# A change to a kernel

A Trainium2 kernel in raw Bass for eight cores. Each change is traced through the code before it is run; then its result is given, and at the end why.

## The inputs

From the reference program:

~~~python
kernel_name = 'mk_conv_seq_d2_conv_nchw64_r2_8c1685'
~~~

The reference program's inputs, by name, type and shape, before any split over the cores:

~~~text
x: float32 [32, 32, 32, 32]
L0_conv_pe_g: float32 [32]
L0_conv_pe_b: float32 [32]
L0_conv_norm1_g: float32 [2, 32]
L0_conv_norm1_b: float32 [2, 32]
L0_conv_qkv_w: float32 [2, 32, 96]
L0_conv_qkv_b: float32 [2, 96]
L0_conv_proj_w: float32 [2, 32, 32]
L0_conv_proj_b: float32 [2, 32]
L0_conv_rpb: float32 [2, 225, 8]
L0_conv_norm2_g: float32 [2, 32]
L0_conv_norm2_b: float32 [2, 32]
L0_conv_fc1_w: float32 [2, 32, 64]
L0_conv_fc1_b: float32 [2, 64]
L0_conv_fc2_w: float32 [2, 64, 32]
L0_conv_fc2_b: float32 [2, 32]
L1_conv_Wg: float32 [16, 32]
L1_conv_bg: float32 [16]
L1_conv_Wz: float32 [32, 16]
L1_conv_bz: float32 [32]
~~~

## The kernel

This version passes the check below. Parts that the changes do not touch are left out, as marked.

~~~python
import itertools
from contextlib import ExitStack
import numpy as np
import concourse.bass as bass
from concourse import mybir
F32 = mybir.dt.float32
F32R = mybir.dt.float32r
ACT = mybir.ActivationFunctionType
ALU = mybir.AluOpType
AX_X = mybir.AxisListType.X
P = 128
CORES = 8
C, SIDE = 32, 32
QUAD = P // C
IMGS = QUAD
TOK = SIDE * SIDE
WS, SHIFT, NH = 8, 4, 8
HD = C // NH
WTOK = WS * WS
SCALE = HD ** -0.5
HID = 2 * C
CI = C // 2
EPS = 1e-5
HALF = 512
HALVES = TOK // HALF
UNITS0 = (SIDE // WS) * (SIDE // (2 * WS))
GCOL = 32
def shape_constants():
# ... lines 29 to 42 left out
    cols["onehot"] = np.tile(np.eye(WTOK, dtype=f), (2, 2))
# ... lines 44 to 63 left out
    for t, differ in enumerate((dx, dy, dx | dy)):
        mask[:, t] = np.tile(np.where(differ, f(-100), f(0)), (2, 1))
# ... lines 66 to 70 left out
    cols["den"] = np.tile(p[:, None] % 32 == CI, (1, C)).astype(f)
    return beside(cols)
def beside(cols):
    at, spans = 0, {}
    for name, a in cols.items():
        spans[name] = (at, at + a.shape[1])
        at += a.shape[1]
    return np.concatenate(list(cols.values()), 1), spans
def window_pairs():
    y, x = np.divmod(np.arange(WTOK), WS)
    return (y[:, None] - y[None] + WS - 1) * (2 * WS - 1) + x[:, None] - x[None] + WS - 1
def lay_out(w):
    f = np.float32
    def images(a):
        return np.tile(a.reshape(C, -1), (QUAD, 1))
    cols = {"pe_g": images(w["pe_g"]), "pe_b": images(w["pe_b"])}
    for b in range(2):
        for name, key, at in (("n1g", "norm1_g", 0), ("n1b", "norm1_b", 0), ("n2g", "norm2_g", 0), ("n2b", "norm2_b", 0),
                              ("qb", "qkv_b", 0), ("kb", "qkv_b", C), ("vb", "qkv_b", 2 * C), ("pb", "proj_b", 0),
                              ("f2b", "fc2_b", 0), ("f1b0_", "fc1_b", 0), ("f1b1_", "fc1_b", C)):
# ... lines 91 to 110 left out
def build(nc, x, consts, spans, weights, places, biases, out):
    ctx = ExitStack()
    with ctx:
        def sb(name, shape, dt=F32, where=ctx):
            return where.enter_context(nc.sbuf_tensor(name, shape, dt))
        def sem(name):
            return ctx.enter_context(nc.semaphore(name))
        ps = ctx.enter_context(nc.psum_tensor("ps", [P, 8, HALF], F32))
# ... lines 119 to 121 left out
        def const(name):
            return cst[:, spans[name][0]:spans[name][1]]
# ... lines 124 to 127 left out
        def v(name):
            return wts[:, places[name][0]:places[name][1]]
# ... lines 130 to 142 left out
        def fold(blk, c):
            return folds[:, blk, c:c + 1]
# ... lines 145 to 152 left out
        hi4 = sb("hi4", [P, TOK], F32R)
        lo4 = sb("lo4", [P, TOK], F32R)
        lop = sb("lop", [P, QUAD, TOK], F32R)
        rop = sb("rop", [P, QUAD, TOK], F32R)
        m16 = sb("m16", [P, 2, 8, 2])
        m8 = sb("m8", [P, 2, 4])
        cr = sb("cr", [4, 2, P], F32R)
        ys = sb("ys", [P, 2, HALF])
        nd2 = sb("nd2", [P, 2, 2 * P])
        rcp = sb("rcp", [P, 2, P])
        tmp = sb("tmp", [P, 2, P])
        res = sb("res", [P, 2, P // SIDE, SIDE])
        sq = sb("sq", [P, HALVES, HALF])
        sd = sb("sd", [P, HALVES, P])
        rs = sb("rs", [P, HALVES, P])
        warm = sb("warm", [P, 16])
        ge = sb("ge", [P, 2, 2, HALF])
        qm = sb("qm", [P, 2, 4, 2, WTOK], F32R)
        kbx = sb("kbx", [P, 2, 4, NH, WTOK], F32R)
        kd = sb("kd", [P, 2, 4, 2, WTOK])
        qx = sb("qx", [P, 2, 4, NH, WTOK])
        ind = sb("ind", [64, 4, P], F32R)
        vx = sb("vx", [P, 2, 4, NH, 32])
        hn = sb("hn", [P, TOK])
        hs = sb("hs", [P, 2, P])
        q32 = sb("q32", [P, 2, 2, WTOK])
        k32 = sb("k32", [P, 2, 2, WTOK])
        mxx = sb("mxx", [64, 2, NH, WTOK], F32R)
        mneg = sb("mneg", [P, 2, 32])
        ex = sb("ex", [P, 2, 4, HALF])
        e3 = ex[:].rearrange("p b t n -> p (b t) n")
        nd = sb("nd", [P, 2, 4, WTOK])
        rden = sb("rden", [P, 2, 4, WTOK])
# ... lines 186 to 195 left out
        (s_cen, s_kept, s_sq, s_var, s_sd, s_rstd, s_bc, s_norm, s_aff, s_f1, s_gelu, s_f2, s_mres) = [
            [sem(f"s_{n}{h}") for h in range(HALVES)]
            for n in "cen kept sq var sd rstd bc norm aff f1 gelu f2 mres".split()]
        (a_hs, a_qk, a_v, a_q32, a_k32, a_qm, a_kb, a_kd, a_qx, a_vx, a_mx, a_red, a_mt, a_mxx, a_s, a_exp,
         a_pv, a_nd, a_den, a_rden, a_ots, a_pr, a_res, a_kbd) = [sem("a_" + n) for n in (
             "hs qk v q32 k32 qm kb kd qx vx mx red mt mxx s exp pv nd den rden ots pr res kbd".split())]
        (n_hi, n_lo, n_mx, n_red, n_m8, n_mt, n_cr, n_g, n_gv, n_s, n_exp, n_pv, n_y, n_z, n_nd, n_rcp, n_tmp,
         n_res, n_zero) = [sem("n_" + n) for n in (
             "hi lo mx red m8 mt cr g gv s exp pv y z nd rcp tmp res zero".split())]
        n_ops = [sem(f"n_ops{i}") for i in range(QUAD)]
        n_c = [sem(f"n_c{u}") for u in range(HALVES * IMGS)]
        n_first = [sem(f"n_first{n}") for n in range(2)]
        n_xq = [sem(f"n_xq{u}") for u in range(HALVES * IMGS)]
        n_out = [sem(f"n_out{n}") for n in range(2)]
        def after(eng, signal, count):
            if count > 0:
                eng.wait_ge(signal, count)
        def units(n, body):
            for i in range(n):
                body(i // 2, i % 2, lambda off: 0 <= i + off < n)
        varsel = const("varsel")
        spread = const("spread").rearrange("p (t n) -> p t n", t=QUAD)
        def half_cols(t, h):
            return t[:, h * HALF:(h + 1) * HALF]
        def turned(h):
            first = h * HALF + SHIFT * SIDE
            count = min(HALF, TOK - first)
            return [(first, count, 0)] + [(0, HALF - count, count)] * (count < HALF)
        def token_half(n, h):
            return turned(h) if n == 4 else [(h * HALF, HALF, 0)]
        def norm_banks(n, h):
            if h == 0 and n in (2, 4):
                return 1, 1, 1
            if (n, h) == (3, 1):
                return 6, 1, 1
            return 2 * h, 2 * h + 1, 4 + h
        def pcen(n, h):
            return ps[:, norm_banks(n, h)[0], :]
        def pvar(n, h):
            return ps[:, norm_banks(n, h)[1], 0:P]
        def pbc(n, h):
            return ps[:, norm_banks(n, h)[2], :]
        def centred(pe, n, h, src):
            for first, count, to in token_half(n, h):
                mm = nc.tensor.matmul(pcen(n, h)[:, to:to + count], centre, src[:, first:first + count], start=True, stop=True)
            mm.then_inc(s_cen[h], 1)
        def variances(pe, n, h):
            pe.wait_ge(s_sq[h], n + 1)
            for t in range(QUAD):
                mm = nc.tensor.matmul(pvar(n, h)[C * t:C * t + C], varsel, sq[:, h, t * P:(t + 1) * P],
                                      start=True, stop=True)
            mm.then_inc(s_var[h], 1)
        def factors(pe, n, h):
            pe.wait_ge(s_rstd[h], n + 1)
            for t in range(QUAD):
                mm = nc.tensor.matmul(pbc(n, h)[:, t * P:(t + 1) * P], spread[:, t], rs[:, h], start=True, stop=True)
            mm.then_inc(s_bc[h], 1)
        def keep_clock(bank, n):
            for _ in range(n):
                nc.tensor.matmul(ps[:, bank, 0:P], centre, centre, start=True, stop=True)
        def squares(act, n, h):
            act.wait_ge(s_cen[h], n + 1)
            nc.scalar.activation(sq[:, h], pcen(n, h), ACT.Square).then_inc(s_sq[h], 1)
        def deviations(act, n, h):
            act.wait_ge(s_var[h], n + 1)
            nc.scalar.activation(sd[:, h], pvar(n, h), ACT.Sqrt, bias=const("eps")).then_inc(s_sd[h], 1)
        def kept(act, n, h, dst):
            act.wait_ge(s_cen[h], n + 1)
            nc.scalar.activation(half_cols(dst, h), pcen(n, h), ACT.Copy).then_inc(s_kept[h], 1)
        def invert(dve, n, h):
            dve.wait_ge(s_sd[h], n + 1)
            nc.vector.reciprocal(rs[:, h], sd[:, h]).then_inc(s_rstd[h], 1)
        def normalised(dve, n, h, dst):
            dve.wait_ge(s_bc[h], n + 1)
            dve.wait_ge(s_kept[h], n + 1)
            nc.vector.tensor_tensor(half_cols(dst, h), half_cols(dst, h), pbc(n, h), ALU.mult).then_inc(s_norm[h], 1)
        def embedded(dve, h):
            dve.wait_ge(s_norm[h], 1)
            nc.vector.tensor_scalar(half_cols(xa, h), half_cols(xa, h), v("pe_g"), v("pe_b"),
                                    ALU.mult, ALU.add).then_inc(s_aff[h], 1)
        loads = itertools.count()
        def table(func):
            n = next(loads)
            nc.scalar.activation(warm[:, n:n + 1], const("eps"), func)
        def expand(pe, blk, h):
            pe.wait_ge(s_norm[h], 2 * blk + 3)
            for f in range(2):
                nc.tensor.matmul(ps[:, 2 * h + f, :], w1[:, blk, f].rearrange("p a b -> p (a b)"),
                                 half_cols(hn, h), start=True, stop=True).then_inc(s_f1[h], 1)
        def gelu(act, blk, h, f):
            act.wait_ge(s_f1[h], 2 * blk + f + 1)
            nc.scalar.activation(ge[:, h, f, :], ps[:, 2 * h + f, :], ACT.Gelu,
                                 bias=fold(blk, 4 + f)).then_inc(s_gelu[h], 1)
        def contract(pe, blk, h):
            pe.wait_ge(s_gelu[h], 2 * blk + 2)
            for f in range(2):
                mm = nc.tensor.matmul(ps[:, 4 + h, :], w2[:, blk, f].rearrange("p a b -> p (a b)"), ge[:, h, f, :],
                                      start=(f == 0), stop=(f == 1))
            mm.then_inc(s_f2[h], 1)
        def mlp_residual(dve, blk, h):
            dve.wait_ge(s_f2[h], blk + 1)
            bank = ps[:, 4 + h, :]
            if blk == 1:
                for first, count, to in turned(h):
                    own = xb[:, first:first + count]
                    op = nc.vector.scalar_tensor_tensor(own, bank[:, to:to + count], v("f2b1"), own, ALU.add, ALU.add)
                op.then_inc(s_mres[h], 1)
                return
            bank, from_rows, to_rows = [t.rearrange("p (y x) -> p y x", x=SIDE) for t in (bank, half_cols(xa, h), half_cols(xb, h))]
            for x0, x1, tx in ((SHIFT, SIDE, 0), (0, SHIFT, SIDE - SHIFT)):
                op = nc.vector.scalar_tensor_tensor(to_rows[:, :, tx:tx + x1 - x0], bank[:, :, x0:x1], v("f2b0"),
                                                    from_rows[:, :, x0:x1], ALU.add, ALU.add)
            op.then_inc(s_mres[h], 1)
        def strip(blk, it):
            if blk == 0:
                return [(0, WS, WS * it)]
            if it < SIDE // WS - 1:
                return [(0, WS, WS * it + SHIFT)]
            return [(0, SHIFT, SIDE - SHIFT), (SHIFT, SHIFT, 0)]
# ... lines 315 to 321 left out
        def bias_loads(u):
            return 16 * ((2, 2) if u < UNITS0 else (4, 6) if u < 2 * UNITS0 - 2 else (6, 10))[u % 2]
        def bias_query_loads(u):
            return 16 * ((0, 0) if u < UNITS0 else (2, 4) if u < 2 * UNITS0 - 2 else (4, 8))[u % 2]
        def pairs(tile, b, a):
            return tile[:, b].rearrange("p (w a) x n -> p w a x n", a=2)[:, :, a]
        def half_of(blk, u):
            return (u % UNITS0 // 2) // 2 if blk == 0 else min(u % UNITS0 // 2, 1)
        def att_tensor(pe, u0, n, mlp, ahead, src):
            blk = u0 // n
            def values(u, b, queries):
                pe.wait_ge(a_hs, u + 1)
                pe.wait_ge(a_q32, queries)
                after(pe, a_vx, u)
                for w in range(2):
                    for j in range(2):
                        mm = nc.tensor.matmul(ps[64 * j:64 * j + 64, 0, P + 64 * w:P + 64 * w + 64],
                                              hs[:, b, 64 * w:64 * w + 64], wv[:, u // UNITS0, j].rearrange("p a c -> p (a c)"),
                                              start=True, stop=True)
                mm.then_inc(a_v, 1)
            def queries_keys(u, b):
                pe.wait_ge(a_hs, u + 1)
                after(pe, a_q32, u)
                after(pe, a_k32, u)
                after(pe, a_vx, u - 1)
                nc.tensor.matmul(ps[:, 0, 0:P], wq[:, u // UNITS0].rearrange("p i c -> p (i c)"), hs[:, b, :], start=True, stop=True)
                nc.tensor.matmul(ps[:, 1, 0:P], wk[:, u // UNITS0].rearrange("p i c -> p (i c)"), hs[:, b, :],
                                 start=True, stop=True).then_inc(a_qk, 1)
            def max_scores(u, b, t):
                if t == 0:
                    pe.wait_ge(a_qm, u + 1)
                    pe.wait_ge(a_kb, u + 1)
                    after(pe, s_biask[b], bias_query_loads(u))
                after(pe, a_red, 4 * u + t - 1)
                nc.tensor.matmul(ps[:, 2 + t % 2, :], qm[:, b, t].rearrange("p j n -> p (j n)"),
                                 kbx[:, b, t].rearrange("p h m -> p (h m)"), start=True, stop=True).then_inc(a_mx, 1)
            def max_rows(u, b):
                pe.wait_ge(a_red, 4 * u + 4)
                after(pe, a_res, u - 2)
                after(pe, a_rden, u - 1)
                for j in range(2):
                    mm = nc.tensor.matmul(ps[32 * j:32 * j + 32, 7, 0:64], mneg[:, b, :],
                                          ident[:, 64 * j:64 * j + 64], start=True, stop=True)
                mm.then_inc(a_mt, 1)
            def exp_scores(u, b, t):
# ... lines 367 to 376 left out
                nc.tensor.matmul(o, ind[:, t], mxx[:, b].rearrange("p h n -> p (h n)"),
                                 start=False, stop=True).then_inc(a_s, 1)
            def sums(u, b):
                pe.wait_ge(a_exp, 4 * u + 4)
                pe.wait_ge(a_vx, u + 1)
                after(pe, a_nd, u)
                for t in range(4):
                    for e in range(2):
                        for g in range(4):
                            h = 2 * g + e
                            mm = nc.tensor.matmul(ps[32 * g:32 * g + 32, 6, 64 * t:64 * t + 64], vx[:, b, t, h, :],
                                                  ex[:, b, t, WTOK * h:WTOK * h + WTOK], start=(e == 0), stop=(e == 1))
                mm.then_inc(a_pv, 1)
            def denominators(u, b):
                pe.wait_ge(a_nd, u + 1)
                after(pe, a_res, u)
                nc.tensor.matmul(pdn, const("shift"), nd[:, b].rearrange("p t n -> p (t n)"),
                                 start=True, stop=True).then_inc(a_den, 1)
            def project(u, b, later):
                pe.wait_ge(a_ots, u + 1)
                if later:
                    pe.wait_ge(a_mxx, u + 3)
                for a in range(2):
                    mm = nc.tensor.matmul(ppr[64 * a:64 * a + 64], wp[:, u // UNITS0].rearrange("p j c -> p (j c)"),
                                          ots[:, b].rearrange("p (w a) n -> p w a n", a=2)[:, :, a], start=True, stop=True)
                mm.then_inc(a_pr, 1)
# ... lines 403 to 473 left out
        def att_scalar(act, u0, n, mlp, ahead):
            blk = u0 // n
            def queries(u, b):
                act.wait_ge(a_qk, u + 1)
                after(act, a_qm, u - 1)
                after(act, a_qx, u - 1)
                nc.scalar.activation(q32[:, b], pq, ACT.Identity, bias=fold(u // UNITS0, 0)).then_inc(a_q32, 1)
            def max_queries(u, b):
                act.wait_ge(a_q32, u + 1)
                after(act, a_mx, 4 * u - 4)
                for a in range(2):
                    for j in range(2):
                        r = slice(64 * a + C * j, 64 * a + C * j + C)
                        op = nc.scalar.activation(pairs(qm, b, a)[r, :, j], q32[r, b], ACT.Copy)
                op.then_inc(a_qm, 1)
            def exp_keys(u, b):
                act.wait_ge(a_k32, u + 1)
                after(act, a_s, 4 * u - 4)
                for a in range(2):
                    for j in range(2):
                        r = slice(64 * a + C * j, 64 * a + C * j + C)
                        op = nc.scalar.activation(pairs(kd, b, a)[r, :, j], k32[r, b], ACT.Copy)
                op.then_inc(a_kd, 1)
            def exps(u, b, t):
                after(act, a_pv, u - 1)
                act.wait_ge(a_s, 4 * u + t + 1)
                nc.scalar.activation(ex[:, b, t, :], ps[:, 4 + t % 2, :], ACT.Exp).then_inc(a_exp, 1)
            def values(u, b):
                act.wait_ge(a_v, u + 1)
# ... lines 503 to 511 left out
            def sums_copy(u, b):
                act.wait_ge(a_pv, u + 1)
                after(act, a_ots, u - 1)
                nc.scalar.activation(nd[:, b].rearrange("p t n -> p (t n)"), po, ACT.Copy).then_inc(a_nd, 1)
# ... lines 516 to 558 left out
        def att_vector(dve, u0, n, tokens, mlp, ahead):
            rows = tokens[:].rearrange("p (y x) -> p y x", x=SIDE)
            blk = u0 // n
            def keys(u, b):
                dve.wait_ge(a_qk, u + 1)
                after(dve, a_kd, u - 1)
                after(dve, a_kb, u - 1)
                nc.vector.tensor_scalar(k32[:, b], pk, fold(u // UNITS0, 1), None, ALU.add).then_inc(a_k32, 1)
            def spread(u, b, a):
                if a == 0:
                    dve.wait_ge(a_q32, u + 1)
                    after(dve, a_s, 4 * u - 4)
                r = slice(64 * a, 64 * a + 64)
                op = nc.vector.tensor_tensor(
                    pairs(qx, b, a)[r], q32[r, b].unsqueeze(2).broadcast_to([64, 2, NH, WTOK]),
                    head8[r].unsqueeze(1).unsqueeze(3).broadcast_to([64, 2, NH, WTOK]), ALU.mult)
                if a == 1:
                    op.then_inc(a_qx, 1)
            def first_keys(u):
                dve.wait_ge(a_k32, u + 1)
                after(dve, a_mx, 4 * u)
                r = slice(64, P)
                nc.vector.tensor_tensor(
                    pairs(kbx, 0, 1)[r], k32[r, 0].unsqueeze(2).broadcast_to([64, 2, NH, WTOK]),
                    head8[r].unsqueeze(1).unsqueeze(3).broadcast_to([64, 2, NH, WTOK]), ALU.mult).then_inc(a_kbd, 1)
            def maxima(u, b, t):
                if t == 0:
                    after(dve, a_mt, u - 1)
                dve.wait_ge(a_mx, 4 * u + t + 1)
                nc.vector.tensor_reduce(mneg[:, b, NH * t:NH * t + NH],
                                        ps[:, 2 + t % 2, :].rearrange("p (h m) -> p h m", h=NH), AX_X, ALU.max,
                                        negate=True).then_inc(a_red, 1)
            def max_spread(u, b):
                dve.wait_ge(a_mt, u + 1)
                after(dve, a_s, 4 * u - 4)
                nc.vector.tensor_tensor(mxx[:, b], pmt.unsqueeze(1).broadcast_to([64, NH, WTOK]),
                                        const("hsel")[0:64].unsqueeze(2).broadcast_to([64, NH, WTOK]),
                                        ALU.mult).then_inc(a_mxx, 1)
            def reciprocals(u, b):
                dve.wait_ge(a_den, u + 1)
                after(dve, a_ots, u - 1)
                nc.vector.reciprocal(rden[:, b].rearrange("p t n -> p (t n)"), pdn).then_inc(a_rden, 1)
            def residual(u, b, it):
                dve.wait_ge(a_pr, u + 1)
                for w in range(2):
                    window = ppr[:, w, :].rearrange("p (r s) -> p r s", s=WS)
                    for r, count, y in strip(blk, it):
                        at = rows[:, y:y + count, 16 * b + 8 * w:16 * b + 8 * w + 8]
                        op = nc.vector.scalar_tensor_tensor(at, window[:, r:r + count], fold(blk, 3), at,
                                                            ALU.add, ALU.add)
                op.then_inc(a_res, 1)
# ... lines 610 to 658 left out
        def att_pool(pool, u0, n, normed, norm, between):
# ... lines 660 to 682 left out
            def normalise(u, b, spreads):
                pool.wait_ge(a_kb, spreads)
                pool.wait_ge(a_rden, u + 1)
                pool.wait_ge(a_nd, u + 1)
                nc.gpsimd.tensor_tensor(ots[:, b], nd[:, b], rden[:, b], ALU.mult).then_inc(a_ots, 1)
            stage(u0, 0, 0)
            stage(u0 + 1, 1, 0)
# ... lines 690 to 709 left out
        def settle(dve, op):
            set_steps[0] += 1
            op.then_inc(s_set, 1)
            dve.wait_ge(s_set, set_steps[0])
        def pool_settle(pool, op):
            pool_steps[0] += 1
            op.then_inc(p_set, 1)
            pool.wait_ge(p_set, pool_steps[0])
        def pfold(blk):
            return ps[:, 6 + blk, 0:64]
        def fold_product(blk, to, w, vector):
            for i in range(QUAD):
                mm = nc.tensor.matmul(pfold(blk)[C * i:C * i + C, to:to + 1], w, vector, start=True, stop=True)
            return mm
        def fold_tensor(blk):
            nc.tensor.matmul(pfold(blk)[:, 16:16 + C], const("sel")[0:C, :], v(f"rp{blk}")[0:C, :], start=True, stop=True)
            for c in range(3):
                fold_product(blk, c, v(f"rq{blk}")[0:C, c * C:(c + 1) * C], v(f"n1b{blk}")[0:C])
            for f in range(2):
                mm = fold_product(blk, 4 + f, v(f"r1{blk}")[0:C, f * C:(f + 1) * C], v(f"n2b{blk}")[0:C])
            mm.then_inc(s_foldmm, 1)
        def fold_values(pe, blk):
            pe.wait_ge(s_fold, blk + 1)
            fold_product(blk, 8, v(f"rp{blk}")[0:C, :], folds[0:C, blk, 2:3]).then_inc(s_foldmm, 1)
        def fold_vector(dve, blk):
            dve.wait_ge(s_foldmm, blk + 1)
            for j in range(2):
                nc.vector.tensor_scalar(wp[:, blk, j, :], pfold(blk)[:, 16:16 + C], const("jsel")[:, j:j + 1], None, ALU.mult)
            nc.vector.tensor_scalar(fold(blk, 0), pfold(blk)[:, 0:1], v(f"qb{blk}"), SCALE, ALU.add, ALU.mult)
            for c, name in ((1, "kb"), (2, "vb"), (4, "f1b0_"), (5, "f1b1_")):
                op = nc.vector.tensor_scalar(fold(blk, c), pfold(blk)[:, c:c + 1], v(f"{name}{blk}"), None, ALU.add)
            op.then_inc(s_fold, 1)
        def fold_last(dve, blk):
            dve.wait_ge(s_foldmm, blk + 3)
            nc.vector.tensor_scalar(fold(blk, 3), pfold(blk)[:, 8:9], v(f"pb{blk}"), None, ALU.add).then_inc(s_fold, 1)
# ... lines 745 to 761 left out
        def attention_zeros(pool):
            pool_settle(pool, nc.gpsimd.memset(vx[:].rearrange("p b t h e -> p (b t h e)"), 0.0))
            for j in range(2):
                for e in range(2):
                    at = 16 + 8 * e + HD * j
                    op = nc.gpsimd.memset(vx[64 * j:64 * j + 64].rearrange("p b t (g e) c -> p (b t) g e c", e=2)
                                          [:, :, :, e, at:at + HD], 1.0)
            return op
# ... lines 770 to 781 left out
        def bias_masked(kind, table):
            to = (bmq if table == 0 else bmk)[:, kind]
            if kind == 3:
                return nc.gpsimd.tensor_copy(to, bm1[:, table])
            return nc.gpsimd.tensor_tensor(
                to, bm1[:, table], mask[:, kind].unsqueeze(1).broadcast_to([P, NH, WTOK]), ALU.add)
        def bias_by_query(act):
            act.wait_ge(s_bq0, 32)
            for a in range(2):
                other = slice(64 - 64 * a, 128 - 64 * a)
                op = nc.scalar.activation(
                    kbx[other].rearrange("p b (w a) h m -> p (b w) a (h m)", a=2)[:, :, a],
                    bq0[other].unsqueeze(1).broadcast_to([64, 4, NH * WTOK]), ACT.Copy)
            op.then_inc(s_bk0, 1)
        def bias_rows(sp, tile, signal, table, b, ws, rows):
            for a in range(2):
                other = slice(64 - 64 * a, 128 - 64 * a)
                to = tile[other].rearrange("p b (w a) h m -> p b a w (h m)", a=2)[:, b, a, ws]
                biases_of = rows(other, table).unsqueeze(1).broadcast_to([64, ws.stop - ws.start, NH * WTOK])
                if tile is kbx:
                    to, biases_of = to.bitcast(F32), biases_of.bitcast(F32)
                sp.dma_start(to, biases_of).then_inc(signal[b], 16)
        def value_weights(pool):
            pool_settle(pool, nc.gpsimd.tensor_tensor(wg1[:], v("wg"), const("gone"), ALU.add))
            pool_settle(pool, nc.gpsimd.tensor_copy(wghi[:], wg1[:]))
            pool_settle(pool, nc.gpsimd.tensor_tensor(wglo[:], wg1[:], wghi[:].bitcast(F32), ALU.subtract))
            gp = const("gpart")
            nc.gpsimd.tensor_scalar(wgt[:], wghi[:].bitcast(F32), gp[:, 0:1], 0.0, ALU.mult, ALU.add)
            pool_settle(pool, nc.gpsimd.tensor_scalar(wgu[:], wglo[:].bitcast(F32), gp[:, 1:2], 0.0, ALU.mult, ALU.add))
            nc.gpsimd.tensor_tensor(gw[:], wgt[:], wgu[:], ALU.add).then_inc(s_gw, 1)
        def split(dve, h):
            dve.wait_ge(s_mres[h], 2)
            for first, count, to in turned(h):
                at = h * HALF + to
                op = nc.vector.tensor_copy(hi4[:, at:at + count], xb[:, first:first + count])
            op.then_inc(n_hi, 1)
            dve.wait_ge(n_hi, h + 1)
            for first, count, to in turned(h):
                at = h * HALF + to
                op = nc.vector.tensor_tensor(lo4[:, at:at + count], xb[:, first:first + count],
                                             hi4[:, at:at + count].bitcast(F32), ALU.subtract)
            op.then_inc(n_lo, 1)
        BLOCKS = TOK // P
        PARTS = HALVES * IMGS
        LEAD = 16
        SCORES = BLOCKS * PARTS
        QUEUED = BLOCKS // 2
        ROWS_AT, VALUES_AT = 10, 12
        SUMS_LAG, COPY_AT, FINISH_AT = 3, 11, 16
        STEPS = SCORES + LEAD + FINISH_AT + 4
        py = ps[:, 6, :]
        pnum, pden = ps[:, 7, 0:P], ps[:, 7, P:2 * P]
        pg = ps[:, 7, 2 * P:4 * P].rearrange("p (m c) -> p m c", m=BLOCKS)
        pm = ps[0:QUEUED, 7, 2 * P:3 * P]
        AHEAD = QUEUED
        def block_and_half(m):
            s = m % (2 * BLOCKS)
            return (s % QUEUED, s // QUEUED) if m < BLOCKS else (s // 2, s % 2)
        def one_of(step, every, count):
            i, rest = divmod(step, every)
            return i if rest == 0 and 0 <= i < count else None
        def scores(out, lhs, rhs, i, nb, h):
            return nc.tensor.matmul(out, lhs[:, i, nb * P:(nb + 1) * P], rhs[:, i, h * HALF:(h + 1) * HALF],
                                    start=True, stop=True)
        def first_operands(copy, h, which, signal):
            at = slice(h * HALF, (h + 1) * HALF)
            for dst, n, part in which:
                op = copy(dst[C * n:C * n + C, 0, at], part[0:C, at].bitcast(F32))
            op.then_inc(signal, 1)
        def nl_tensor(pe):
            def max_scores(m):
                i, s = divmod(m, 2 * BLOCKS)
                if s == 0:
                    pe.wait_ge(n_ops[i], OPERANDS)
                if m in (AHEAD, BLOCKS):
                    for signal in n_first:
                        pe.wait_ge(signal, 1 + m // BLOCKS)
                after(pe, n_red, m - 2)
                scores(ps[:, m % 3, :], lop[0:P - 1], rop[0:P - 1], i, *block_and_half(m)).then_inc(n_mx, 1)
            def max_scores_ahead(m):
                if m == 2:
                    pe.wait_ge(s_gelu[1], 4)
                max_scores(m)
            def max_rows(u):
                pe.wait_ge(n_m8, u + 1)
                after(pe, n_cr, u)
                after(pe, n_gv, (u + 1) // 2)
                after(pe, n_nd, u - 2)
                nc.tensor.transpose(pm, m8[:, u % 2, :], ident).then_inc(n_mt, 1)
            def values(i):
                pe.wait_ge(n_cr, 2 * i + 1)
                for m in range(BLOCKS):
                    mm = nc.tensor.matmul(pg[:, m, :], lop[:, i, m * P:(m + 1) * P], gw[:], start=True, stop=True)
                mm.then_inc(n_g, 1)
            def exp_scores(e):
                u, nb = divmod(e, BLOCKS)
                if nb == 0:
                    pe.wait_ge(n_c[u], 16)
                after(pe, n_exp, e - 2)
                scores(ps[:, 3 + e % 3, :], lop, rop, u // 2, nb, u % 2).then_inc(n_s, 1)
            def sums(u, q):
                pe.wait_ge(n_exp, BLOCKS * u + QUEUED * (q + 1))
                if q == 0:
                    pe.wait_ge(n_gv, u // 2 + 1)
                    after(pe, n_y, u)
                for s in range(QUEUED):
                    nb = QUEUED * q + s
                    mm = nc.tensor.matmul(py[C * s:C * s + C, :], gv[:, u // 2 % 2, nb, :], e3[:, nb, :],
                                          start=(q == 0), stop=(q == 1))
                mm.then_inc(n_pv, 1)
            def finish(u):
                pe.wait_ge(n_y, u + 1)
                if u % 2 == 0:
                    pe.wait_ge(n_gv, min(u // 2 + 2, IMGS))
                pe.wait_ge(n_cr, min(u + 3, PARTS))
                after(pe, n_nd, u)
                for o, w in ((pnum, v("wz")), (pden, const("den"))):
                    for q in range(QUAD):
                        mm = nc.tensor.matmul(o[C * q:C * q + C, :], w, ys[:, u % 2, q * P:(q + 1) * P],
                                              start=True, stop=True)
                mm.then_inc(n_z, 1)
            def rest():
                for step in range(STEPS):
                    e = step - LEAD
                    if AHEAD <= step < SCORES:
                        max_scores(step)
                    if AHEAD <= step < LEAD:
                        keep_clock(6, 1)
                    if 0 <= e < SCORES:
                        exp_scores(e)
                    if (q := one_of(e - SUMS_LAG - QUEUED + 1, QUEUED, 2 * PARTS)) is not None:
                        sums(q // 2, q % 2)
                    if (u := one_of(step - ROWS_AT, BLOCKS, PARTS)) is not None:
                        max_rows(u)
                    if (i := one_of(step - VALUES_AT, 2 * BLOCKS, IMGS)) is not None:
                        values(i)
                    if (u := one_of(e - FINISH_AT, BLOCKS, PARTS)) is not None:
                        finish(u)
            return max_scores_ahead, rest
        def add_tokens(engine, u):
            t = tmp[:, u % 2, :].rearrange("p (y x) -> p y x", x=SIDE)
            own = xq[:, u, :].rearrange("p (y x) -> p y x", x=SIDE)
            for x0, x1 in ((0, SIDE - SHIFT), (SIDE - SHIFT, SIDE)):
                tx = (x0 + SHIFT) % SIDE
                op = engine.tensor_tensor(res[:, u % 2, :, tx:tx + x1 - x0], t[:, :, x0:x1], own[:, :, x0:x1], ALU.add)
            return op
        def nl_vector(dve):
            def maxima(m):
                i, s = divmod(m, 2 * BLOCKS)
                nb, half = block_and_half(m)
                dve.wait_ge(n_mx, m + 1)
                nc.vector.tensor_reduce(m16[:, i % 2, nb, half:half + 1], ps[:, m % 3, :], AX_X,
                                        ALU.max).then_inc(n_red, 1)
                if s % BLOCKS == BLOCKS - 1:
                    u = m // BLOCKS
                    dve.wait_ge(n_red, m + 1)
                    after(dve, n_mt, u - 1)
                    blocks = slice(QUEUED * (u % 2), QUEUED * (u % 2) + QUEUED)
                    nc.vector.tensor_reduce(m8[:, u % 2, :], m16[:, i % 2, blocks], AX_X, ALU.max,
                                            negate=True).then_inc(n_m8, 1)
            def invert_sums(u, part):
                at = part * P // 2
                if part == 0:
                    dve.wait_ge(n_nd, u + 1)
                    after(dve, n_tmp, u - 1)
                nc.vector.reciprocal(rcp[:, u % 2, at:at + P // 2], nd2[:, u % 2, P + at:P + at + P // 2])\
                    .then_inc(n_rcp, 1)
            def finish_last(u):
                dve.wait_ge(n_z, u + 1)
                after(dve, n_tmp, u - 1)
                nc.vector.reciprocal(rcp[:, u % 2, :], pden).then_inc(n_rcp, 1)
                dve.wait_ge(n_rcp, 2 * u + 1)
                dve.wait_ge(n_res, u)
                nc.vector.tensor_tensor(tmp[:, u % 2, :], pnum, rcp[:, u % 2, :], ALU.mult).then_inc(n_tmp, 1)
                dve.wait_ge(n_tmp, u + 1)
                dve.wait_ge(n_xq[u], 16 * QUAD)
                dve.wait_ge(n_out[u % 2], 16 * QUAD * (u // 2))
                add_tokens(nc.vector, u).then_inc(n_res, 1)
            def rest():
                split(dve, 1)
                dve.wait_ge(n_lo, 2)
                for part in ((rop, 2, lo4),), ((lop, 1, lo4), (lop, 2, hi4)):
                    first_operands(nc.vector.tensor_copy, 1, part, n_first[0])
                for step in range(AHEAD - 1, STEPS):
                    if step < SCORES:
                        maxima(step)
                    for part in range(2):
                        if (u := one_of(step - LEAD - FINISH_AT - 1 - 2 * part, BLOCKS, PARTS - 1)) is not None:
                            invert_sums(u, part)
                finish_last(PARTS - 1)
            return maxima, rest
        def nl_scalar(act):
            def shift_rows(u):
                act.wait_ge(n_mt, u + 1)
                nc.scalar.activation(cr[:, u % 2, :], pm, ACT.Copy).then_inc(n_cr, 1)
            def copy_values(i):
                act.wait_ge(n_g, i + 1)
                after(act, n_pv, 4 * (i - 1))
                nc.scalar.activation(gv[:, i % 2], pg, ACT.Copy).then_inc(n_gv, 1)
            def copy_sums(u):
                act.wait_ge(n_pv, 2 * u + 2)
                after(act, n_z, u - 1)
                nc.scalar.activation(ys[:, u % 2, :], py, ACT.Copy).then_inc(n_y, 1)
            def copy_result(u):
                act.wait_ge(n_z, u + 1)
                after(act, n_tmp, u - 1)
                nc.scalar.activation(nd2[:, u % 2, :], ps[:, 7, 0:2 * P], ACT.Copy).then_inc(n_nd, 1)
            act.wait_ge(n_hi, 2)
            for part in ((rop, 0, hi4), (rop, 1, hi4)), ((lop, 0, hi4),):
                first_operands(lambda out, at: nc.scalar.activation(out, at, ACT.Copy), 1, part, n_first[1])
            for step in range(STEPS):
                e = step - LEAD
                if 0 <= e < SCORES:
                    act.wait_ge(n_s, e + 1)
                    after(act, n_pv, e // QUEUED - 1)
                    nc.scalar.activation(e3[:, e % BLOCKS, :], ps[:, 3 + e % 3, :], ACT.Exp).then_inc(n_exp, 1)
                if (u := one_of(step - ROWS_AT, BLOCKS, PARTS)) is not None:
                    shift_rows(u)
                if (i := one_of(step - VALUES_AT, 2 * BLOCKS, IMGS)) is not None:
                    copy_values(i)
                if (u := one_of(e - COPY_AT, BLOCKS, PARTS)) is not None:
                    copy_sums(u)
                if (u := one_of(e - FINISH_AT, BLOCKS, PARTS - 1)) is not None:
                    copy_result(u)
        def nl_pool(pool):
            def finish(u):
                pool.wait_ge(n_rcp, 2 * u + 2)
                after(pool, n_res, u - 1)
                nc.gpsimd.tensor_tensor(tmp[:, u % 2, :], nd2[:, u % 2, 0:P], rcp[:, u % 2, :], ALU.mult).then_inc(n_tmp, 1)
                pool.wait_ge(n_tmp, u + 1)
                pool.wait_ge(n_xq[u], 16 * QUAD)
                after(pool, n_out[u % 2], 16 * QUAD * (u // 2))
                add_tokens(nc.gpsimd, u).then_inc(n_res, 1)
            for u in range(PARTS - 1):
                finish(u)
        OPERANDS = 6 * 16
        ROWS = P // SIDE
        def image_rows(u, q):
            return ((u % 2) * HALF // SIDE + ROWS * q + SHIFT) % SIDE
        def nl_sync(sp):
            def operands(i, at=slice(0, TOK)):
                r = slice(C * i, C * i + C)
                for dst, parts in ((lop, (hi4, lo4, hi4)), (rop, (hi4, hi4, lo4))):
                    for n, part in enumerate(parts):
                        sp.dma_start(dst[C * n:C * n + C, i, at].bitcast(F32), part[r, at].bitcast(F32)).then_inc(n_ops[i], 16)
            def shift_row(u):
                sp.wait_ge(n_cr, u + 1)
                h = u % 2
                sp.dma_start(rop[P - 1:P, u // 2, h * HALF:(h + 1) * HALF].bitcast(F32), cr[:, u % 2, :].bitcast(F32))\
                    .then_inc(n_c[u], 16)
            def beside(u):
                i = u // 2
                for q in range(QUAD):
                    y = image_rows(u, q)
                    sp.dma_start(xq[C * q:C * q + C, u, :], xb[C * i:C * i + C, y * SIDE:y * SIDE + P]).then_inc(n_xq[u], 16)
            def store(u):
                sp.wait_ge(n_res, u + 1)
                for q in range(QUAD):
                    y = image_rows(u, q)
                    sp.dma_start(out[u // 2, :, y:y + ROWS, :], res[C * q:C * q + C, u % 2]).then_inc(n_out[u % 2], 16)
            sp.wait_ge(n_lo, 1)
            operands(0, slice(0, HALF))
            for i in range(IMGS - 1):
                beside(2 * i)
            sp.wait_ge(n_lo, 2)
            operands(1)
            shift_row(0)
# ... lines 1049 to 1060 left out
        TOTAL = 2 * UNITS0
        FIRST_CONSTS = spans["img4"][0]
        CONST_LOADED = 16
        FOLDED = 4
        @block.sync
        def _(sp):
            sp.dma_start(cst[:, 0:FIRST_CONSTS], consts[:, 0:FIRST_CONSTS]).then_inc(s_const, 16)
            sp.dma_start(wts[:], weights).then_inc(s_wts, 16)
            sp.dma_start(cst[:, FIRST_CONSTS:], consts[:, FIRST_CONSTS:]).then_inc(s_rest, 16)
            for b in range(2):
                bias_rows(sp, qx, s_biasq, 1, b, slice(0, 2), lambda other, n: biases[0, n])
# ... lines 1072 to 1074 left out
            def masked(kind):
                def rows(other, n):
                    table = bmq[other, kind] if n == 0 else bm1[other, 1] if kind == PLAIN else bmk[other, kind]
                    return table.rearrange("p h m -> p (h m)")
                return rows
            RIGHT, BELOW, BOTH, PLAIN = range(4)
            tiles = ((kbx, s_biask, a_mx), (qx, s_biasq, a_s))
            sp.wait_ge(p_mask, 7)
            for n, (tile, signal, used) in enumerate(tiles):
                sp.wait_ge(used, 4 * UNITS0)
                bias_rows(sp, tile, signal, n, 0, slice(0, 2), masked(PLAIN))
                bias_rows(sp, tile, signal, n, 1, slice(0, 1), masked(PLAIN))
                bias_rows(sp, tile, signal, n, 1, slice(1, 2), masked(RIGHT))
            for b in range(2):
                for n, (tile, signal, used) in enumerate(tiles):
                    sp.wait_ge(used, 4 * (TOTAL - 3 + b))
                    if b == 0:
                        bias_rows(sp, tile, signal, n, 0, slice(0, 2), masked(BELOW))
# ... lines 1093 to 1096 left out
            for n in range(2):
                sp.wait_ge(n_out[n], 16 * QUAD * PARTS // 2)
        @block.gpsimd
        def _(pool):
# ... lines 1101 to 1120 left out
            def rows_beside(u):
                tile, i = ((lop, 1.0), (rop, 0.0))[u % 2], u // 2
                if i < IMGS:
                    pool.wait_ge(a_kb, min(UNITS0 + u + 3, 2 * UNITS0))
                    pool.wait_ge(a_hs, min(UNITS0 + u + 4, 2 * UNITS0))
                    pool.wait_ge(a_ots, UNITS0 + max(u - 1, 0))
                    nc.gpsimd.memset(tile[0][3 * C:P, i].bitcast(F32), tile[1]).then_inc(n_zero, 1)
                    pool.wait_ge(n_zero, u + 1)
            att_pool(pool, UNITS0, UNITS0, xa, 3, rows_beside)
            nl_pool(pool)
        @block.tensor
        def _(pe):
# ... lines 1133 to 1189 left out
            centred(pe, 4, 1, xb)
            variances(pe, 4, 1)
            keep_clock(7, 5)
            factors(pe, 4, 1)
            keep_clock(7, 3)
            expand(pe, 1, 1)
            pe.wait_ge(n_zero, 2 * IMGS)
            pe.wait_ge(s_gw, 1)
            max_scores_ahead, rest = nl_tensor(pe)
            for m in range(AHEAD - 1):
                max_scores_ahead(m)
            contract(pe, 1, 1)
            max_scores_ahead(AHEAD - 1)
            keep_clock(7, 10)
            rest()
        @block.scalar
        def _(act):
            x_q = x.rearrange("i c h w -> (i c) (h w)")
            for h in range(HALVES):
                act.dma_start(half_cols(xa, h), x_q[:, h * HALF:(h + 1) * HALF]).then_inc(s_x[h], 16)
            for r in range(2):
                act.dma_start(bq0[64 * r:64 * r + 64], biases[0, 0]).then_inc(s_bq0, 16)
# ... lines 1212 to 1259 left out
        def _(dve):
# ... lines 1261 to 1280 left out
            def second_half(step):
                if step == 0:
                    normalised(dve, 2, 1, hn)
                elif step == 1:
                    mlp_residual(dve, 0, 1)
                elif step == 2:
                    invert(dve, 3, 1)
                else:
                    normalised(dve, 3, 1, xa)
            att_vector(dve, UNITS0, UNITS0, xb, 4, second_half)
            split(dve, 0)
            invert(dve, 4, 1)
            normalised(dve, 4, 1, hn)
            maxima_ahead, rest = nl_vector(dve)
            for m in range(AHEAD - 1):
                maxima_ahead(m)
            mlp_residual(dve, 1, 1)
            rest()
def kernel(**inputs):
    import concourse.bacc as bacc
    from concourse.bass_utils import run_bass_kernel_spmd
    nc = bacc.Bacc("TRN2", target_bir_lowering=False, num_devices=CORES)
    consts, spans = shape_constants()
    repeated = {}
    def give(name, a):
        a = np.ascontiguousarray(a)
        repeated[name] = a
        return nc.dram_tensor(name, a.shape, mybir.dt.from_np(a.dtype), kind="ExternalInput").ap()
    images = np.ascontiguousarray(inputs["x"]).reshape(CORES, IMGS, C, SIDE, SIDE)
    x = nc.dram_tensor("x_dram", [IMGS, C, SIDE, SIDE], F32, kind="ExternalInput").ap()
# ... lines 1311 to 1315 left out
    out = nc.dram_tensor("out_dram", [IMGS, C, SIDE, SIDE], F32, kind="ExternalOutput").ap()
# ... lines 1317 to 1321 left out
~~~

## The check

Each version is built for the chip and then run in the instruction-level simulator with its race detector on. The run must end, and the outputs must be finite and agree with the reference within bounds. A version can fail by a data race, a semaphore race, a deadlock, NaN or inf, wrong values, a read of memory that it has not written, or a refusal by the build. The simulator fills memory that was never written with NaN and refuses most reads of bytes that still belong to an earlier tile.

## Change 1, to the kernel above

~~~diff
--- before.py
+++ after.py
@@ -169,6 +169,7 @@
         ge = sb("ge", [P, 2, 2, HALF])
         qm = sb("qm", [P, 2, 4, 2, WTOK], F32R)
         kbx = sb("kbx", [P, 2, 4, NH, WTOK], F32R)
+        hx = kbx[:].rearrange("p b t h m -> p (b t h m)").rearrange("p (i n) -> p i n", i=IMGS)
         kd = sb("kd", [P, 2, 4, 2, WTOK])
         qx = sb("qx", [P, 2, 4, NH, WTOK])
         ind = sb("ind", [64, 4, P], F32R)
@@ -205,6 +206,8 @@
         n_ops = [sem(f"n_ops{i}") for i in range(QUAD)]
         n_c = [sem(f"n_c{u}") for u in range(HALVES * IMGS)]
         n_first = [sem(f"n_first{n}") for n in range(2)]
+        n_hx = [sem(f"n_hx{i}") for i in range(IMGS)]
+        n_hx_late = sem("n_hx_late")
         n_xq = [sem(f"n_xq{u}") for u in range(HALVES * IMGS)]
         n_out = [sem(f"n_out{n}") for n in range(2)]
         def after(eng, signal, count):
@@ -827,16 +830,18 @@
         SCORES = BLOCKS * PARTS
         QUEUED = BLOCKS // 2
         ROWS_AT, VALUES_AT = 10, 12
-        SUMS_LAG, COPY_AT, FINISH_AT = 3, 11, 16
+        SUMS_LAG, COPY_AT, FINISH_AT = 3, 11, 14
+        GROUP = 4
         STEPS = SCORES + LEAD + FINISH_AT + 4
         py = ps[:, 6, :]
         pnum, pden = ps[:, 7, 0:P], ps[:, 7, P:2 * P]
         pg = ps[:, 7, 2 * P:4 * P].rearrange("p (m c) -> p m c", m=BLOCKS)
         pm = ps[0:QUEUED, 7, 2 * P:3 * P]
-        AHEAD = QUEUED
+        AHEAD = GROUP
         def block_and_half(m):
             s = m % (2 * BLOCKS)
             return (s % QUEUED, s // QUEUED) if m < BLOCKS else (s // 2, s % 2)
+        top_parts = ((lop, rop), (rop, rop), (lop, lop), (hx, hx))
         def one_of(step, every, count):
             i, rest = divmod(step, every)
             return i if rest == 0 and 0 <= i < count else None
@@ -849,21 +854,44 @@
                 op = copy(dst[C * n:C * n + C, 0, at], part[0:C, at].bitcast(F32))
             op.then_inc(signal, 1)
         def nl_tensor(pe):
-            def max_scores(m):
+            def max_score(m):
+                i = m // (2 * BLOCKS)
+                t = m % GROUP
+                nb, h = block_and_half(m)
+                r = slice(C * t, C * t + C)
+                lhs, rhs = top_parts[t]
+                nc.tensor.matmul(ps[:, t, :], lhs[r, i, nb * P:(nb + 1) * P], rhs[r, i, h * HALF:(h + 1) * HALF],
+                                 start=True, stop=True).then_inc(n_mx, 1)
+            def max_group(g):
+                m = GROUP * g
                 i, s = divmod(m, 2 * BLOCKS)
                 if s == 0:
                     pe.wait_ge(n_ops[i], OPERANDS)
+                    pe.wait_ge(n_hx[i], 16)
                 if m in (AHEAD, BLOCKS):
                     for signal in n_first:
                         pe.wait_ge(signal, 1 + m // BLOCKS)
-                after(pe, n_red, m - 2)
-                scores(ps[:, m % 3, :], lop[0:P - 1], rop[0:P - 1], i, *block_and_half(m)).then_inc(n_mx, 1)
-            def max_scores_ahead(m):
-                if m == 2:
+                    pe.wait_ge(n_hx_late, 1)
+                for t in range(GROUP):
+                    if m >= BLOCKS:
+                        if t % 2 == 0:
+                            pe.wait_ge(n_red, m - GROUP + t + 2)
+                    else:
+                        after(pe, n_red, m - GROUP + t + 1)
+                    max_score(m + t)
+            def max_scores_ahead(ms):
+                if ms[0] == 0:
+                    pe.wait_ge(n_ops[0], OPERANDS)
+                    pe.wait_ge(n_hx[0], 16)
+                else:
                     pe.wait_ge(s_gelu[1], 4)
-                max_scores(m)
+                for m in ms:
+                    max_score(m)
             def max_rows(u):
-                pe.wait_ge(n_m8, u + 1)
+                if u == 0:
+                    pe.wait_ge(n_m8, 1)
+                else:
+                    pe.wait_ge(n_red, BLOCKS * u + BLOCKS)
                 after(pe, n_cr, u)
                 after(pe, n_gv, (u + 1) // 2)
                 after(pe, n_nd, u - 2)
@@ -878,7 +906,7 @@
                 if nb == 0:
                     pe.wait_ge(n_c[u], 16)
                 after(pe, n_exp, e - 2)
-                scores(ps[:, 3 + e % 3, :], lop, rop, u // 2, nb, u % 2).then_inc(n_s, 1)
+                scores(ps[:, 4 + e % 2, :], lop, rop, u // 2, nb, u % 2).then_inc(n_s, 1)
             def sums(u, q):
                 pe.wait_ge(n_exp, BLOCKS * u + QUEUED * (q + 1))
                 if q == 0:
@@ -903,8 +931,8 @@
             def rest():
                 for step in range(STEPS):
                     e = step - LEAD
-                    if AHEAD <= step < SCORES:
-                        max_scores(step)
+                    if AHEAD <= step < SCORES and step % GROUP == 0:
+                        max_group(step // GROUP)
                     if AHEAD <= step < LEAD:
                         keep_clock(6, 1)
                     if 0 <= e < SCORES:
@@ -926,19 +954,23 @@
                 op = engine.tensor_tensor(res[:, u % 2, :, tx:tx + x1 - x0], t[:, :, x0:x1], own[:, :, x0:x1], ALU.add)
             return op
         def nl_vector(dve):
-            def maxima(m):
-                i, s = divmod(m, 2 * BLOCKS)
+            def first_maxima(m):
                 nb, half = block_and_half(m)
                 dve.wait_ge(n_mx, m + 1)
-                nc.vector.tensor_reduce(m16[:, i % 2, nb, half:half + 1], ps[:, m % 3, :], AX_X,
+                nc.vector.tensor_reduce(m16[:, 0, nb, half:half + 1], ps[:, m % GROUP, :], AX_X,
                                         ALU.max).then_inc(n_red, 1)
-                if s % BLOCKS == BLOCKS - 1:
-                    u = m // BLOCKS
-                    dve.wait_ge(n_red, m + 1)
-                    after(dve, n_mt, u - 1)
-                    blocks = slice(QUEUED * (u % 2), QUEUED * (u % 2) + QUEUED)
-                    nc.vector.tensor_reduce(m8[:, u % 2, :], m16[:, i % 2, blocks], AX_X, ALU.max,
+                if m == BLOCKS - 1:
+                    dve.wait_ge(n_red, BLOCKS)
+                    nc.vector.tensor_reduce(m8[:, 0, :], m16[:, 0, 0:QUEUED], AX_X, ALU.max,
                                             negate=True).then_inc(n_m8, 1)
+            def maxima(m):
+                u, s = divmod(m, BLOCKS)
+                dve.wait_ge(n_mx, m + 2)
+                after(dve, n_mt, u - 1)
+                t = m % GROUP
+                nc.vector.tensor_reduce(m8[:, u % 2, s // 2:s // 2 + 1],
+                                        ps[:, t:t + 2, :].rearrange("p t n -> p (t n)"), AX_X, ALU.max,
+                                        negate=True).then_inc(n_red, 2)
             def invert_sums(u, part):
                 at = part * P // 2
                 if part == 0:
@@ -960,16 +992,20 @@
             def rest():
                 split(dve, 1)
                 dve.wait_ge(n_lo, 2)
-                for part in ((rop, 2, lo4),), ((lop, 1, lo4), (lop, 2, hi4)):
+                for part in ((lop, 2, hi4),), ((rop, 2, lo4), (lop, 1, lo4)):
                     first_operands(nc.vector.tensor_copy, 1, part, n_first[0])
-                for step in range(AHEAD - 1, STEPS):
-                    if step < SCORES:
+                first_maxima(2)
+                first_maxima(3)
+                for step in range(AHEAD, STEPS):
+                    if step < BLOCKS:
+                        first_maxima(step)
+                    elif step < SCORES and step % 2 == 0:
                         maxima(step)
                     for part in range(2):
                         if (u := one_of(step - LEAD - FINISH_AT - 1 - 2 * part, BLOCKS, PARTS - 1)) is not None:
                             invert_sums(u, part)
                 finish_last(PARTS - 1)
-            return maxima, rest
+            return first_maxima, rest
         def nl_scalar(act):
             def shift_rows(u):
                 act.wait_ge(n_mt, u + 1)
@@ -994,7 +1030,7 @@
                 if 0 <= e < SCORES:
                     act.wait_ge(n_s, e + 1)
                     after(act, n_pv, e // QUEUED - 1)
-                    nc.scalar.activation(e3[:, e % BLOCKS, :], ps[:, 3 + e % 3, :], ACT.Exp).then_inc(n_exp, 1)
+                    nc.scalar.activation(e3[:, e % BLOCKS, :], ps[:, 4 + e % 2, :], ACT.Exp).then_inc(n_exp, 1)
                 if (u := one_of(step - ROWS_AT, BLOCKS, PARTS)) is not None:
                     shift_rows(u)
                 if (i := one_of(step - VALUES_AT, 2 * BLOCKS, IMGS)) is not None:
@@ -1012,6 +1048,8 @@
                 pool.wait_ge(n_xq[u], 16 * QUAD)
                 after(pool, n_out[u % 2], 16 * QUAD * (u // 2))
                 add_tokens(nc.gpsimd, u).then_inc(n_res, 1)
+            pool.wait_ge(n_hi, 2)
+            nc.gpsimd.tensor_copy(hx[3 * C:P, 0, HALF:TOK], hi4[0:C, HALF:TOK].bitcast(F32)).then_inc(n_hx_late, 1)
             for u in range(PARTS - 1):
                 finish(u)
         OPERANDS = 6 * 16
@@ -1024,6 +1062,7 @@
                 for dst, parts in ((lop, (hi4, lo4, hi4)), (rop, (hi4, hi4, lo4))):
                     for n, part in enumerate(parts):
                         sp.dma_start(dst[C * n:C * n + C, i, at].bitcast(F32), part[r, at].bitcast(F32)).then_inc(n_ops[i], 16)
+                sp.dma_start(hx[3 * C:P, i, at].bitcast(F32), hi4[r, at].bitcast(F32)).then_inc(n_hx[i], 16)
             def shift_row(u):
                 sp.wait_ge(n_cr, u + 1)
                 h = u % 2
@@ -1196,10 +1235,9 @@
             pe.wait_ge(n_zero, 2 * IMGS)
             pe.wait_ge(s_gw, 1)
             max_scores_ahead, rest = nl_tensor(pe)
-            for m in range(AHEAD - 1):
-                max_scores_ahead(m)
+            max_scores_ahead((0, 1))
             contract(pe, 1, 1)
-            max_scores_ahead(AHEAD - 1)
+            max_scores_ahead((2, 3))
             keep_clock(7, 10)
             rest()
         @block.scalar
@@ -1292,7 +1330,7 @@
             invert(dve, 4, 1)
             normalised(dve, 4, 1, hn)
             maxima_ahead, rest = nl_vector(dve)
-            for m in range(AHEAD - 1):
+            for m in range(2):
                 maxima_ahead(m)
             mlp_residual(dve, 1, 1)
             rest()
~~~

### Trace

**Step 1. Hunks in diff order.**
- `hx` is a view of `kbx` as [P, 4, 1024], F32R.
- New semaphores: `n_hx` (4) and `n_hx_late`.
- `FINISH_AT` goes from 16 to 14, `GROUP = 4`, and `AHEAD = GROUP`; `top_parts` pairs row strips with operands.
- `max_scores` becomes `max_score`/`max_group`: contraction over 32 rows, banks 0 to 3 in place of 0 to 2.
- `max_rows` waits on `n_red` when u > 0.
- Exp scores move from banks 3, 4, 5 to banks 4, 5, on PE and in the ACT read.
- `rest` on PE calls `max_group` every fourth step.
- DVE: `first_maxima` for m < 8; then `maxima` reduces two banks into `m8`, `n_red` += 2.
- DVE first-operand parts are reordered.
- Pool copies `hi4` into `hx` for image 0, half 1; SP gains one DMA in `operands`.
- The PE and DVE lead-ins run scores 0,1 and then 2,3.

**Step 2. `hx` bytes.** `kbx` holds 2·4·8·64 = 4096 elements per partition, and `hx` is 4·1024 = 4096, so the view fits without growth. Is `kbx` still in use when it is overwritten? SP writes `hx` after `sp.wait_ge(n_lo, 1)`. DVE raises `n_lo` in `split(dve, 0)`, behind `att_vector`, whose `maxima` waits `a_mx >= 4*u + t + 1` for the score matmuls that read `kbx`. Parts of `att_vector` are not printed, but by those waits the last readers of `kbx` precede the DMA.

**Step 3. Operands of the first groups.** For m = 0..3, nb = 0..3 and half = 0, so only columns 0:512 of image 0 are read. They come from `operands(0, slice(0, HALF))`, with `n_ops[0] >= 96` and `n_hx[0] >= 16`. For m = 4..7, half = 1 enters as the moving side. t = 0 and 1 read `rop` strips 0 and 1, in ACT's first part. t = 2 reads `lop` strip 2, now DVE's first part. t = 3 reads `hx`, written by Pool. The waits at m = 4 are `n_first` >= 1 on both and `n_hx_late >= 1`. At m = 8 the stationary side reaches half 1: `lop` strip 0 is ACT's second part, covered by `n_first >= 2`. Every strip has a writer before its read.

**Step 4. Values of the maxima.** The new scores use only hi·hi: `lop` strip 0 with `rop` strip 0, `rop` strip 1 (hi) with itself, `lop` strip 2 (hi) with itself, and `hx`. The result lacks the two cross terms. It serves only as the softmax shift, which cancels between numerator and denominator; a slightly different shift leaves the quotient alone. No wrong value follows.

**Step 5. Banks of the max scores.** The four matmuls sit in different row tiles. Would two of them share a bank? t selects both row strip and bank, `ps[:, t, :]`, so different row tiles write different banks. Reuse: m = 4..7 waits `n_red >= m - 4 + t + 1`, that is 1, 2, 3, 4, the exact reduction of bank t. For m = 8, t = 0 waits 6 and t = 2 waits 8. For m = 12, the waits are 10 and 12; scores 8,9 raise `n_red` to 10 and 10,11 raise it to 12. The last group, m = 60, waits 58 and 60. These counts fit the two-bank reductions.

**Step 6. Lead-in banks.** Banks 2 and 3 belonged to `expand(pe, 1, 1)` and its GELU reads. Scores 2 and 3 wait `s_gelu[1] >= 4`, both GELUs of both blocks, so the reads are over.

**Step 7. Exp banks.** The changed lines are `scores(ps[:, 4 + e % 2, :], ...)` on PE and the ACT read of `ps[:, 4 + e % 2, :]`. The guard is unchanged: `after(pe, n_exp, e - 2)`. With three banks, score e reused the bank read by exp e-3; `n_exp >= e - 2` means exps 0..e-3 are complete, exactly enough. With two banks, score e reuses the bank of exp e-2, whose completion brings `n_exp` to e-1. Does the wait fall one short?
- e = 0 writes bank 4, e = 1 writes bank 5.
- e = 2 writes bank 4; `after` receives 0 and emits no wait. ACT's exp 0 reads bank 4 once `n_s >= 1`.
- e = 3 writes bank 5 and waits `n_exp >= 1`, exp 0 only; exp 1 may still be reading bank 5.
- e = 10 waits `n_exp >= 8`; exp 8 of bank 4 would need 9.
- e = 63 waits 61; exp 61 needs 62.

**Step 8. Does another PE wait supply the missing order?** Between score 0 (step 16) and score 2 (step 18), PE meets score 1 with `n_exp` count -1, so no wait; step 17 has no group, since 17 % 4 = 1. At step 18 `max_rows(1)` comes after the score. Its `n_red` wait, and those of `max_group(4)`, are for DVE reductions, which do not wait on any exp; `max_group(4)` also waits `n_ops[1]` and `n_hx[1]` for SP's DMAs, which do not either. `values(0)` was at step 12. `sums` waits on `n_exp`: the first runs at e = 6 and waits 4, after score 6 is issued; that equals e-2 and orders nothing extra for score 6, which reuses exp 4's bank and needs 5. `finish(0)` is first at e = 14. Nothing on PE before score 2 depends on exp 0.

The consequence is a TensorE write into bank 4, all partitions, unordered with a ScalarE read of the same bytes. The Trainium skill's PSUM page says a PE write and an ACT read of one bank and quadrant together raise a collision, and that hardware does not arbitrate.

**Step 9. Is there an earlier stop?** First users of banks 4 and 5 in this phase: score 0 waits `n_c[0] >= 16`, reached through `n_cr`, `n_mt`, `n_m8` and thus DVE's work after `mlp_residual(dve, 1, 1)`. This is ordered. Deadlock: `max_rows(1)` at step 18 waits `n_red >= 16`, and group 3 (scores 12..15) was issued at step 12. `max_rows(u)` at step 10+8u needs `n_nd` u-2; the copy of result u-3 comes at step 6+8u, earlier. Pool's new wait `n_hi >= 2` follows DVE's `split(dve, 1)`, which needs only `s_mres[1] >= 2`, raised by the MLP residual before it. No cycle appears.

**Step 10. Earlier finish.** `finish(0)` runs at e = 14, step 30. It needs `n_gv >= 2` (values(1) at step 28), `n_cr >= 3` (rows(2) at step 26) and `n_y >= 1` (copy at e = 11). All are issued earlier on their queues. `invert_sums` moves with `FINISH_AT` to steps 31 and 33 and waits `n_nd`. It holds.

**Step 11. Weighing.** The shift approximation, the alias and the maxima counts close. What remains is the exp double buffer: the bank rotation shrank to two while the release count stayed at `e - 2`. The missing edge exists on every schedule from e = 2 on, and the race detector should report PE's write to bank 4 against ACT's exp read. The forecast is a data race.

Verdict before the run: it fails with a data race (chance of passing: 4 in 100).

### Result

The version failed with a data race.

~~~text
PsumBankConflict: PSUM bank conflict (core 0): Activation READ(ps) and the earlier PE WRITE(ps) both use PSUM bank 4, partitions 0-31, and nothing orders them: the earlier instruction is PE instruction #1153 and engine Activation is only synchronized with PE instructions through #1151.
Prior Instruction I-2343 :  PE Matmult out=[dt.float32@ps_set+2048:[[4096, 128], [1, 512]]] in=[dt.float32r@rop_set:[[4096, 128], [1, 512]], dt.float32r@lop_set+256:[[4096, 128], [1, 128]]] start_tensor_calc=True stop_tensor_calc=True tile_size=(128, 128) tile_position=(0, 0)  update:S[n_s]++1
Current Instruction I-3478 : ACT Activation wait:S[n_s]>=1 out=[dt.float32@ex_set:[[4096, 128], [1, 512]]] in=[dt.float32@ps_set+2048:[[4096, 128], [1, 512]], 0, 1, 0] func=ActivationFunctionType.Exp  update:S[n_exp]++1
~~~

## Trying a fix

Step 7 found this fault. PE's #1153 writes score 2 (`lop_set+256`, bank 4), while Activation's exp 0 waits only `S[n_s]>=1`, hence #1151. With two banks, score e needs `n_exp >= e - 1`. Only this release count is short; the max-score and bank-7 counts printed hold.

~~~diff
--- before.py
+++ after.py
@@ -906,5 +906,5 @@
                 if nb == 0:
                     pe.wait_ge(n_c[u], 16)
-                after(pe, n_exp, e - 2)
+                after(pe, n_exp, e - 1)
                 scores(ps[:, 4 + e % 2, :], lop, rop, u // 2, nb, u % 2).then_inc(n_s, 1)
             def sums(u, q):
~~~

Score e now follows exps 0 to e-2, so score 2 waits for exp 0 and score 63 for exp 61, the last reader of each bank. Exp e-2 needs only sums issued by score e-4, so the stronger wait closes no cycle. The remaining risk is a second fault hidden by the first, in the alias `hx`, the earlier finish or the left-out lines; the printed counts make that unlikely. Chance of passing: 88 in 100.

The patched version passed the check.

The pass confirms the cause: the raised count cures the race with no order to spare, giving up only the overlap of score e with exp e-2; the patched version was not run on a chip. The forecast's "Exp e-2 needs only sums issued by score e-4" is too narrow. Exp 15 also queues on ACT behind `copy_result(0)`, whose `finish(0)` is issued at e = 14, still before score 17.

## Why change 1 failed

The deciding rule, that PE and ACT uses of one bank and quadrant need an order, is in the message and in the Trainium skill's PSUM page. The passing kernel met it with `3 + e % 3`, where score e reuses exp e-3's bank and `e - 2` suffices. Without that order, overlap on a chip raises `PSUM_COLLISION` and damages data, and exp 0 could even read score 2 (not run).

The trace in hindsight. Steps 7 and 8 decided it, and both hold. The patched version keeps the `hx` view, the hi-only maxima, the two-bank reductions and `FINISH_AT = 14`. Its pass settles, for the simulator, the doubts closed in steps 2 to 6, 9 and 10. Step 2 rested partly on left-out lines of the attention code for the last readers of `kbx`. No second fault showed.

To carry over. When a PSUM rotation shrinks from three banks to two, recount the writer's wait: score e must wait for exp e-2, so the completion count must be e-1 where three banks needed only e-2.
